# A change to a kernel

A Trainium2 kernel in raw Bass. Each change is traced through the code before it is run; then its result is given, and at the end why.

## The inputs

The reference program's inputs, by name, type and shape:

~~~text
x: float32 [4, 512, 256]
ctx_1024: float32 [4, 512, 256]
fside_BxSxS2_0: float32 [4, 512, 512]
mask_BxSxS2_ik1: int32 [4, 512, 512]
L0_attn_a_param: float32 [256]
L0_attn_w_in: float32 [8, 32, 32]
L0_attn_w_a: float32 [8, 32, 32]
L0_xattn_in_proj_w: float32 [768, 256]
L0_xattn_in_proj_b: float32 [768]
L0_xattn_out_w: float32 [256, 256]
L0_xattn_out_b: float32 [256]
L0_ffn_W_fc: float32 [1024, 256]
L0_ffn_b_fc: float32 [1024]
L0_ffn_A_fc: float32 [16, 256]
L0_ffn_B_fc: float32 [1024, 16]
L0_ffn_W_proj: float32 [256, 1024]
L0_ffn_b_proj: float32 [256]
L0_ffn_A_proj: float32 [16, 1024]
L0_ffn_B_proj: float32 [256, 16]
L1_attn_in_proj_weight: float32 [768, 256]
L1_attn_in_proj_bias: float32 [768]
L1_attn_out_proj_weight: float32 [256, 256]
L1_attn_out_proj_bias: float32 [256]
L1_xattn_wq_k: float32 [256, 256]
L1_xattn_wq_b: float32 [256]
L1_xattn_wk_k: float32 [256, 256]
L1_xattn_wk_b: float32 [256]
L1_xattn_wv_k: float32 [256, 256]
L1_xattn_wv_b: float32 [256]
L1_xattn_wo_k: float32 [256, 256]
L1_xattn_wo_b: float32 [256]
L1_ffn_g1: float32 [256]
L1_ffn_Wq: float32 [256, 256]
L1_ffn_Wdkv: float32 [256, 128]
L1_ffn_Wuk: float32 [128, 256]
L1_ffn_Wuv: float32 [128, 256]
L1_ffn_Wo: float32 [256, 256]
L1_ffn_g2: float32 [256]
L1_ffn_gate_w: float32 [256, 8]
L1_ffn_w1: float32 [8, 256, 512]
L1_ffn_w2: float32 [8, 512, 256]
~~~

## The kernel

This version passes the check below. Parts that the changes do not touch are left out, as marked.

~~~python
import concourse.bass as bass
from concourse import mybir
from contextlib import ExitStack
F32 = mybir.dt.float32
BF16 = mybir.dt.bfloat16
F16 = mybir.dt.float16
I32 = mybir.dt.int32
U32 = mybir.dt.uint32
ALU = mybir.AluOpType
ACT = mybir.ActivationFunctionType
AX = mybir.AxisListType
P = 128
NB, S, D = 4, 512, 256
H, HD = 16, 16
NT = S // P
NC = D // P
G, J = 4, 4
F = 1024
NF = F // P
R = 16
LAT = 128
NE, EH = 8, 512
NH = EH // P
BANK = 512
QSCALE = 0.25
LN_EPS, RMS_EPS = 1e-5, 1e-6
LORA_SCALING = 2.0
QMAX = 127.0
ROUND = 1.5 * 2.0 ** 23
NEG = -998244352.0
LOWEST = -3.0e38
RMAX = bass.bass_isa.ReduceOp.max
Q_PARTS = (0, 0, 1, 1, 0, 2)
K_PARTS = (0, 1, 0, 1, 2, 0)
ROWS = len(Q_PARTS) * HD
Q_SLOPE = ROWS
K_SLOPE = ROWS + 3
ALL_ROWS = ROWS + 9
CLAMPED = {h: (0 if h < 7 else 1 if h < 9 else 2, 2 if h % 2 == 0 else 1) for h in range(11)}
CLAMP_SCALE = 128.0
CLAMP_AT = {}
_at = 0
for _h, (_d, _n) in CLAMPED.items():
    CLAMP_AT[_h] = _at
    _at += _n * (S - _d * P)
CLAMP_COLS = _at
PACK = [
# ... lines 48 to 55 left out
for _name, _n in PACK:
    PACK_AT[_name] = (_at, _n)
    _at += _n
PACK_COLS = _at
FFN_AT = PACK_AT["fc"][0]
GATES_END = PACK_AT["l0_qb"][0]
QKV = 3 * NC * D
QKVO = QKV + NC * D
CONST = {"ident": 0, "tri_q": P, "tri_k": 2 * P, "clamp_ident": 3 * P}
CONST_COLS = 4 * P
BATCHES = ((0, 1), (2, 3))
TILES = [(2 * S * len(batch) - NE) // P + NE for batch in BATCHES]
WEIGHT_SLOTS = 3
GATHERS = 3
ROUTE, _at = {}, 0
for _name, _n in [("tri", P // 2), ("ones", P // 2), ("numbers", max(TILES)), ("one", NE)] + [
        (f"run{_k}", NE * NT * len(_batch)) for _k, _batch in enumerate(BATCHES)]:
    ROUTE[_name] = (_at, _n)
    _at += _n
ROUTE_COLS = _at
XIN_AT = GATES_END + ROUTE_COLS
GATHER_AT = XIN_AT + 2 * D
assert GATHER_AT + GATHERS * D <= PACK_AT["m_lat"][0]
WINDOW, ALIBI, MASKED, CAUSAL = range(4)
UNITS = 4 * NB
QUADS = {WINDOW: 1, ALIBI: NT, MASKED: NT, CAUSAL: NT}
S_BANKS = (0, 1, 2)
T_BANKS = (3, 4)
V_BANK = 5
SIDE_BANKS = (6, 7)
LATE_BANKS = S_BANKS + T_BANKS + (V_BANK,)
PROBS = 3
GROUPED = 2
MAXIMA = 4
def kind_of(u):
    return u // NB
def quads(u):
    return QUADS[kind_of(u)]
def seq_of(u):
    return u % NB
def corrections(h, q):
    first, n = CLAMPED.get(h, (NT, 0))
    return [(d, CLAMP_AT[h] + m * (S - first * P) + (d - first) * P) for d in range(first, q + 1) for m in range(n)]
def masked_on_tensor(n):
    return n < 2
FAMILY = {"RS": "LS", "RZ": "LZ"}
NORM_AFTER = {WINDOW: 1, ALIBI: 3, MASKED: 4}
def batch_of(b):
    return [k for k, batch in enumerate(BATCHES) if b in batch][0]
def norm_buffer(n):
    return {0: 0, 2: 0, 5: 0, 7: 2}.get(n, 1)
def streams():
    before, later, ops, score, turned, keys, grouped, values, recips, normal = ([] for _ in range(10))
    mask, loads, outs, routes, rows, experts, weights, sums, quant, ffn = ([] for _ in range(10))
    quant += [("LP", n, k) for n in range(2) for k in range(4)] + [("QM",), ("QS",)]
    quant += [("QZ", n, k) for n in range(2) for k in range(2)]
    loads += [("WS", 0)]
    for u in range(UNITS):
# ... lines 114 to 131 left out
        else:
# ... lines 133 to 135 left out
            if b == BATCHES[batch_of(b)][-1]:
                k = batch_of(b)
                n = TILES[k]
                routes += [("RB", k)] + [("SX", c, t) for c in BATCHES[k] for t in range(NT)]
                weights += [("EW", k, i, j) for i in range(n) for j in range(2)]
                rows += [("EX", k, i) for i in range(n)]
                experts += [("EH", k, 0), ("EU", k, 0), ("EH", k, 1)]
                for i in range(1, n):
# ... lines 144 to 166 left out
            values += [("C", u, g)]
            recips += [("R", u, g)]
        normal += [("N", u, 0), ("N", u, 1)]
    return [ops, turned, values, recips, normal, loads, outs, mask, weights, rows, before, later, routes, sums, grouped,
            keys, score, quant, ffn, experts]
SIDE_KINDS = ("LP", "GT", "TR", "LT", "QK", "VP", "OU", "UP", "DN", "HT", "RO", "RB", "EH", "EU", "ED")
FREES_SIDE = {"LP": "ACT", "GT": "ACT", "ZT": "ACT", "TR": "ACT", "LT": "ACT", "UP": "ACT", "HT": "ACT", "EH": "ACT", "ED": "ACT", "RB": "DVE",
              "QK": "DVE", "VP": "DVE", "OU": "DVE", "DN": "DVE", "RO": "DVE", "EU": "DVE"}
def side_items(st):
    if st[0] == "ZT":
        return [st, st]
    return [st] if st[0] in SIDE_KINDS and not (st[0] == "DN" and st[3] > 0) else []
def late(st):
    return st[0] in ("EH", "EU", "ED") and st[1] == len(BATCHES) - 1
def tile_at(k, i):
    return sum(TILES[:k]) + i
def tile_steps(kind, at):
    k = 0
    while at >= TILES[k]:
        at -= TILES[k]
        k += 1
    return (kind, k, at)
def parts_of(st, rings):
    kind, rest = st[0], st[1:]
    side = []
# ... lines 192 to 198 left out
    mm = 0.92
# ... lines 200 to 207 left out
    if kind in ("WL", "WO"):
# ... lines 209 to 236 left out
        src = {0: (("ZT", b), "ACT"), 1: (("OU", b, 1), "DVE"), 2: (("DN", b, 1, 3), "DVE"), 3: (("OU", NB + b, 1), "DVE"),
               4: (("OU", 2 * NB + b, 1), "DVE"), 7: (("CG", b, NT - 1), "DVE")}[n]
# ... lines 239 to 241 left out
        src = (("LZ", b, 4), "DVE") if n == 5 else (("OU", 3 * NB + b, 1), "DVE")
# ... lines 243 to 248 left out
        more = [(("TR", 3 * NB + b - 1, 1, 1), "PE") if b else (("UP", NB - 1, NF - 1), "PE")] if n == 5 else []
# ... lines 250 to 253 left out
        src = {(0, 1): ("LZ", b, 0), (1, 0): ("LZ", b, 1), (1, 1): ("LZ", b, 2), (2, 1): ("LZ", b, 3), (3, 1): ("RZ", b, 5)}[a, f]
# ... lines 255 to 263 left out
        more = [(("DN", b - 1, 1, 3), "PE")] if b else [(("QZ", 1, 1), "DVE")]
# ... lines 265 to 270 left out
        more = [(("QZ", 1, 1), "DVE")] if b == 0 else []
# ... lines 272 to 279 left out
        more = [(("WS", a), "DVE")] + ([(("CL", u), "SP")] if o and u and a in (WINDOW, MASKED) else [])
# ... lines 281 to 289 left out
        more = [(("LT", u), "ACT")] if a == CAUSAL else ([(("CL", u), "SP")] if u else []) if a != ALIBI else [(("TR", u, 1, 1), "ACT")]
# ... lines 291 to 294 left out
        more = [(("T", u - 1, 2 * h + 1, quads(u - 1) - 1, J - 1), "PE")] if u else []
# ... lines 296 to 302 left out
        more = ([(("MN", b, i - 1), "DVE")] if i else
                room.get(b, [(("V", 2 * NB + b - 2, G - 1, NT - 1), "PE"), (("S", 2 * NB + b - 2, G - 1, NT - 1, J - 1), "DVE")]))
# ... lines 305 to 313 left out
        more = [(("OP", u, g // 2), "SP")]
# ... lines 315 to 343 left out
        more = [(("M", u, g), "SP")]
# ... lines 345 to 353 left out
        slot = []
# ... lines 355 to 362 left out
        more = [(("ML", seq_of(u), 2), "SP")]
# ... lines 364 to 369 left out
        more = [(("T", u, g, s, J - 1), "ACT"), (("VP", u, 1), "DVE")]
# ... lines 371 to 379 left out
        more = [(("C", i // G, i % G), "SP"), (("R", i // G, i % G), "DVE")] if i >= 0 else []
# ... lines 381 to 392 left out
        more = [(("XB", u, 1), "POOL")] if a != CAUSAL else []
# ... lines 394 to 414 left out
    if kind == "SX":
        b, t = rest
        return [("POOL", 2.4, [(("RB", batch_of(b)), "DVE")], 1.3)]
    if kind in ("EW", "EX", "EH", "EU", "ED"):
        k, i = rest[:2]
        at = tile_at(k, i)
        if kind == "EW":
            room = [(tile_steps(("EU", "ED")[rest[2]], at - WEIGHT_SLOTS), "PE")] if at >= WEIGHT_SLOTS else []
            return [("SP", 1.0, [(("RB", k), "DVE"), (("V", 3 * NB - 1, G - 1, NT - 1), "PE")] + room, 1.6)]
        if kind == "EX":
            room = [(tile_steps("EH", at - 2), "PE")] if at > 1 else []
            return [("SP", 0.5, [(("SX", BATCHES[k][-1], NT - 1), "POOL")] + room, 0.6)]
        last = [(("S", UNITS - 1, G - 1, NT - 1, J - 1), "DVE"), (("C", UNITS - 1, G - 1), "ACT")] if late(st) else []
        if kind == "EH":
            return [("PE", 0.3, side + last + [(("EX", k, i), "SP")]), ("ACT", 0.4, [(tile_steps("EU", at - 2), "PE")] if at > 1 else [])]
        if kind == "EU":
            return [("PE", 2 * mm, side + last + [(("EW", k, i, 0), "SP"), (("EH", k, i), "ACT")]),
                    ("ACT", 0.65, [(tile_steps("ED", at - 2), "PE")] if at > 1 else []), ("DVE", 0.72, [])]
        return [("PE", 2 * mm, side + last + [(("EW", k, i, 1), "SP"), (("EU", k, i), "DVE")]),
                ("ACT", 0.45, [(tile_steps("ED", at - 2), "SP")] if at > 1 else []), ("SP", 0.5, [], 0.6)]
    if kind == "CG":
        b, t = rest
# ... lines 437 to 442 left out
    raise ValueError(kind)
HOP = 0.15
LANDING = 1.9
ATTENTION = ("S", "P", "M", "T", "E", "V", "C", "R", "N", "QK", "SL", "VP", "OP", "OU", "TR", "CL")
LAG = {"P": -29.7, "N": -1.4, "E": 3.7, "LT": -29.6, "VP": -13.3, "RZ": 1.2, "RA": -0.2, "ML": 8.0, "OP": 3.5, "XB":
       2.2, "CL": 1.2, "SQ": -16.4, "DC": -6.1, "ZT": -3.2, "DN": -7.7, "UP": 0.2, "AL": 3.5, "LP": 0.5, "SC": -3.0,
       "ST": -7.3, "QZ": 1.4, "GE": 1.1, "QK": -5.2, "ED": 0.6, "RC": 0.2, "EX": -1.6, "CG": 7.9, "QM": -5.8, "WL":
       4.7, "WO": 1.4, "RO": -0.6, ("P", 2): -1.4, ("OP", 0): -25.0, ("SL", 0): -6.1, "OU": 0.1, ("SL", 2): -2.1,
       ("C", 2): 0.8, ("C", 3): -29.0, ("E", 3): -29.2, ("C", 1): -21.7, ("OP", 3): -14.1, ("CL", 3): 5.7, "EW": -0.5,
       ("VP", 3): 3.9, ("TR", 2): 0.9, ("E", 2): -7.5, ("OP", 2): 2.6, ("OP", 1): 2.4, "HT": -0.5, ("M", 3): -0.7,
       ("CL", 1): -17.7, ("CL", 2): 9.6, ("TR", 3): -9.4, ("QK", 2): -18.9, ("P", 0): -1.7, "WS": -3.5, "RB": 0.1}
def lag(st):
    more = LAG.get((st[0], kind_of(st[1])), 0.0) if st[0] in ATTENTION else 0.0
    return LAG.get(st[0], 0.0) + more
def plan():
    strands = streams()
    heads = [0] * len(strands)
    rings = {"side": [], "late": [], "s": [], "t": [], "q": []}
    ready, free, order, pe_runs = {}, dict.fromkeys(("PE", "DVE", "ACT", "POOL", "SP", "DMA"), 0.0), [], []
    while True:
        best = None
        for i, strand in enumerate(strands):
            if heads[i] == len(strand):
                continue
            found = parts_of(strand[heads[i]], rings)
            needs = [key for part in found for key in part[2]]
            if any(key not in ready for key in needs):
                continue
            begin = max([free[found[0][0]]] + [ready[key] for key in found[0][2]]) + lag(strand[heads[i]])
            if best is None or begin < best[0] - 0.02:
                best = (begin, i, found)
        if best is None:
            break
        _, i, found = best
        st = strands[i][heads[i]]
        heads[i] += 1
        at = 0.0
        for engine, us, needs, *moved in found:
            at = max([at, free[engine]] + [ready[key] for key in needs]) + us
            if engine == "PE":
                pe_runs.append((len(order), free["PE"], at - us, at))
            free[engine] = at
            at += HOP
            if moved:
                free["DMA"] = max(at - 0.5 * us, free["DMA"]) + moved[0]
                at = max(at, free["DMA"]) + LANDING
            ready[st, engine] = at
        order.append(st)
        rings["late" if late(st) else "side"] += side_items(st)
        if st[0] == "S":
            rings["s"].append(st)
        if st[0] in ("M", "T"):
            rings["t"].append(st)
        if st[0] == "T" and st[4] == J - 1:
            rings["q"].append(st[1:4])
    left = [strand[heads[i]] for i, strand in enumerate(strands) if heads[i] < len(strand)]
    assert not left, left
    return order, ready, pe_runs
FILL_MM, FILL_SHARE, FILL_FROM, FILL_UPTO, FILL_WINDOW, FILL_BUSY = 0.056, 0.6, 0.4, 40, 3.4, 0.75
def next_of_rings(order):
    rings, items = {"s": [], "t": [], "side": [], "late": [], "v": []}, []
    for i, st in enumerate(order):
        if st[0] == "S":
            rings["s"].append((i, st))
        elif st[0] in ("M", "T"):
            rings["t"].append((i, st))
        elif st[0] == "V" and st[3] == 0:
            rings["v"].append((i, st))
        elif side_items(st):
            rings["late" if late(st) else "side"] += [(i, item) for item in side_items(st)]
    return rings
def fill(order, ready, pe_runs):
    rings, at = next_of_rings(order), dict.fromkeys(("s", "t", "side", "late", "v"), 0)
    ends = {"s": len(S_BANKS), "t": len(T_BANKS), "side": len(SIDE_BANKS), "late": len(LATE_BANKS), "v": 1}
    lp = [i for i, st in enumerate(order) if st[0] == "GT"][0]
    busy, out, done = [], [], 0
    for i, before, begin, end in pe_runs:
# ... lines 520 to 548 left out
ORDER = fill(_order, _ready, _runs)
COUNT, _n = {}, {}
for _st in ORDER:
    _k = FAMILY.get(_st[0], _st[0])
    _n[_k] = _n.get(_k, 0) + 1
    COUNT[_st] = _n[_k]
SIDE_ITEMS = [item for st in ORDER if not late(st) for item in side_items(st)]
SIDE_AT = {st: SIDE_ITEMS.index(st) for st in ORDER if side_items(st) and not late(st)}
LATE_ITEMS = [st for st in ORDER if late(st)]
LATE_AT = {st: i for i, st in enumerate(LATE_ITEMS)}
S_ITEMS = [st for st in ORDER if st[0] == "S"]
S_AT = {st: i for i, st in enumerate(S_ITEMS)}
T_ITEMS = [st for st in ORDER if st[0] in ("M", "T")]
T_AT = {st: i for i, st in enumerate(T_ITEMS)}
QUAD_ITEMS = [("V", u, g, s) for u in range(UNITS) for g in range(G) for s in range(quads(u))]
QUAD_AT = {st: i for i, st in enumerate(QUAD_ITEMS)}
NORMS = [st for st in ORDER if st[0] in ("LS", "RS")]
def nth(*st):
    return COUNT[st]
def norm_before(st):
    mine = [x for x in NORMS[:NORMS.index(st)] if norm_buffer(x[2]) == norm_buffer(st[2])]
    return mine[-1] if mine else None
class Tally:
    def __init__(self):
        self.count = 0
    def one(self):
        self.count += 1
        return 1
def decoder(nc, ins, out):
    ctx = ExitStack()
    with ctx:
        def sb(name, shape, dt=F32):
            return ctx.enter_context(nc.sbuf_tensor(name, shape, dt))
        def sem(name):
            return ctx.enter_context(nc.semaphore(name))
# ... lines 584 to 587 left out
        y2 = sb("y2", [P, NT, D])
        xt = sb("xt", [P, NC, S])
        ct = sb("ct", [P, NC, S])
        qs = sb("qs", [P, H, S], BF16)
        ks = sb("ks", [P, H, S], BF16)
        va = [sb(f"va{i}", [P, NT, H, 32]) for i in range(2)]
        ones = sb("ones", [P, 32])
        prob = sb("prob", [P, PROBS, J, S])
        rest = sb("rest", [P, NC, S])
        parts = sb("parts", [P, 2, 3, NC, S], BF16)
        oraw = [sb(f"oraw{i}", [P, S]) for i in range(2)]
        otc = sb("otc", [P, NC, S])
        rs = sb("rs", [P, S])
        rinv = sb("rinv", [P, S])
        sums = [sb(f"sums{i}", [P, J * S // P]) for i in range(2)]
# ... lines 603 to 621 left out
        place = sb("place", [P, 2, NB, NT], U32)
        share = sb("share", [P, 2, NB, NT])
        of_tile = sb("of_tile", [P, sum(TILES)], U32)
        ps = ctx.enter_context(nc.psum_tensor("ps", [P, 8 * BANK], F32))
        def bank(b):
            return ps[:, b * BANK:(b + 1) * BANK]
        def side_bank(*st, i=0):
            if late(st):
                return bank(LATE_BANKS[LATE_AT[st] % len(LATE_BANKS)])
            return bank(SIDE_BANKS[(SIDE_AT[st] + i) % len(SIDE_BANKS)])
        def score_bank(*st):
            return bank(S_BANKS[S_AT[st] % len(S_BANKS)])
        def key_bank(*st):
            return bank(T_BANKS[T_AT[st] % len(T_BANKS)])
        def w(name):
            at, n = PACK_AT[name]
            return pack[:, at:at + n] if at < FFN_AT else room_a[:, at - FFN_AT:at - FFN_AT + n]
        def w3(name, a):
            return w(name).rearrange("p (a n) -> p a n", a=a)
# ... lines 641 to 650 left out
        def masks(b):
            at = room_a if b % 2 == 0 else room_b
            neg = at[:, 0:1024].bitcast(BF16).rearrange("p (a s) -> p a s", a=NT)
            negt = at[:, 1024:2048].bitcast(BF16).rearrange("p (a s) -> p a s", a=NT)
            return neg, negt, at[:, 2048:4096].rearrange("p (a s) -> p a s", a=NT)
        slots = [room_a[:, 0:2048], room_a[:, 2048:4096], room_b[:, 0:2048]]
        w1 = [slot[:, 0:NC * EH].rearrange("p (c n) -> p c n", c=NC) for slot in slots]
        w2 = [slot[:, NC * EH:].rearrange("p (m n) -> p m n", m=NH) for slot in slots]
        eh = [room_b[:, 2048 + i * EH:2048 + (i + 1) * EH].rearrange("p (m s) -> p m s", m=NH) for i in range(2)]
        hx = [room_b[:, 3072 + i * D:3072 + (i + 1) * D].rearrange("p (c s) -> p c s", c=NC) for i in range(2)]
# ... lines 661 to 663 left out
        rank = ct[:, 1, :].rearrange("p (a n) -> p a n", a=2)
        def route(name):
            at, n = ROUTE[name]
            return pack[:, GATES_END + at:GATES_END + at + n]
        tri, all_ones = route("tri").bitcast(BF16), route("ones").bitcast(BF16)
        xs = [nc.dram_tensor(f"sorted_{k}", (n * P, D), F32, kind="Internal").ap() for k, n in enumerate(TILES)]
        ys = [nc.dram_tensor(f"expert_out_{k}", (n * P, D), F32, kind="Internal").ap() for k, n in enumerate(TILES)]
# ... lines 671 to 673 left out
        def weight(n):
            return wa[:, n * NC * D:(n + 1) * NC * D].rearrange("p (c n) -> p c n", c=NC)
# ... lines 676 to 681 left out
        Q_BIAS = {WINDOW: small[:, 8:10], ALIBI: small[:, 10:12], MASKED: small[:, 16:18]}
        K_BIAS = {WINDOW: w("l0_kb"), ALIBI: w("l1_kb"), MASKED: w("x_kb")}
        V_BIAS = {WINDOW: "l0_vb", ALIBI: "l1_vb", MASKED: "x_vb"}
        O_BIAS = {WINDOW: "l0_ob", ALIBI: "l1_ob", MASKED: "x_ob"}
# ... lines 686 to 695 left out
        s_op = [sem(f"operands_of_half_{h}_loaded") for h in range(2)]
        s_ml = [[sem(f"mask_{i}_of_{b}_loaded") for i in range(3)] for b in range(2)]
        s_e1 = [sem(f"expert_up_{i}_loaded") for i in range(WEIGHT_SLOTS)]
        s_e2 = [sem(f"expert_down_{i}_loaded") for i in range(WEIGHT_SLOTS)]
        s_consts = sem("routing_constants_loaded")
        s_zf = sem("places_zeroed")
        s_sx = [sem(f"batch_{k}_sorted") for k in range(len(BATCHES))]
        s_ex = [sem(f"sorted_tokens_{i}_loaded") for i in range(2)]
# ... lines 704 to 714 left out
        s_v = sem("vector_steps")
# ... lines 716 to 735 left out
        s_tr = sem("turned")
# ... lines 737 to 753 left out
        s_s = sem("scores_ready")
# ... lines 755 to 758 left out
        s_t = sem("key_major_ready")
        s_exp = sem("exp_done")
        s_e = sem("weighed")
        s_pv = sem("values_summed")
# ... lines 763 to 777 left out
        s_route = sem("places_ready")
        s_eh = sem("sorted_tokens_turned")
        s_hx = sem("sorted_tokens_copied")
        s_eu = sem("expert_up_product")
        s_th = sem("expert_tanh")
        s_es = sem("expert_silu")
        s_ed = sem("expert_down_product")
        s_edc = sem("expert_down_copied")
        s_ea = sem("expert_added")
        def side_freed(st):
            freed = {"LP": s_lpc, "GT": s_gate, "ZT": s_zc, "TR": s_xt, "LT": s_lat, "UP": s_hid, "HT": s_htc, "QK": s_f,
                     "VP": s_va, "OU": s_res, "DN": s_down, "RO": s_lg, "RB": s_rbc, "EH": s_hx, "EU": s_es, "ED": s_edc}[st[0]]
            return freed, DOWN[st[1:3]] if st[0] == "DN" else COUNT[st]
        DOWN = {st[1:3]: i + 1 for i, st in enumerate(x for x in ORDER if x[0] == "DN" and x[3] == 3)}
        def op_count(u, h):
            return 16 * 2 * len(Q_PARTS) * (u + 1)
        block = ctx.enter_context(nc.Block())
        @block.sync
        def _(sp):
# ... lines 797 to 811 left out
            for st in ORDER:
# ... lines 813 to 828 left out
                elif kind == "OP":
# ... lines 830 to 832 left out
                    if u:
                        sp.wait_ge(s_t, nth("T", u - 1, 2 * h + 1, quads(u - 1) - 1, J - 1))
                    heads = slice(H // 2 * h, H // 2 * (h + 1))
                    for o, dst, slots in ((1, ks, K_PARTS), (0, qs, Q_PARTS)):
                        for slot in range(len(slots)):
                            sp.dma_start(dst[slot * HD:(slot + 1) * HD, heads, :], parts[:, o, slots[slot], h, :]).then_inc(s_op[h], 16)
                    if u == NB:
                        sp.dma_start(qs[Q_SLOPE:Q_SLOPE + 3, heads, :], ins["q_rows"][:, heads, :]).then_inc(s_alibi[h], 16)
                elif kind == "ML":
                    b, i = st[1:]
# ... lines 843 to 846 left out
                    elif b == 1:
                        sp.wait_ge(s_s, nth("S", 2 * NB - 1, G - 1, NT - 1, J - 1))
                        sp.wait_ge(s_t, nth("T", 2 * NB - 1, G - 1, NT - 1, J - 1))
                    else:
                        sp.wait_ge(s_max, nth("S", 2 * NB + b - 2, G - 1, NT - 1, J - 1))
                        sp.wait_ge(s_pv, nth("V", 2 * NB + b - 2, G - 1, NT - 1))
                    dst, src = masks(b)[2], ("mask", "mask_t", "group")[i]
                    sp.dma_start(dst if i == 2 else dst.bitcast(I32), ins[src][b]).then_inc(s_ml[b % 2][i], 16)
                elif kind == "M":
                    u, g = st[1:]
                    at = Q_SLOPE + 6 if kind_of(u) == ALIBI else ROWS
                    sp.wait_ge(s_mc, nth("M", u, g))
                    sp.dma_start(qs[at:at + 3, J * g:J * g + J, :], mrow[g % 2][:, :]).then_inc(s_md[g % 2], 16)
                elif kind == "C":
                    u, g = st[1:]
                    i = g % 2
                    sp.wait_ge(s_oc, nth("C", u, g))
                    sp.dma_start(sums[i][:, :], oraw[i][HD:P:32, :]).then_inc(s_spread[i], 16)
                    if u:
                        sp.wait_ge(s_ou, nth("OU", u - 1, 1))
# ... lines 867 to 869 left out
                elif kind == "R":
# ... lines 871 to 874 left out
                    if before >= 0:
                        sp.wait_ge(s_o, nth("N", before // 2, before % 2))
                    sp.dma_start(rs[64 * i:64 * i + 64:HD, :], sums[i][:, :]).then_inc(s_rows[i], 16)
                elif kind == "ZF":
                    k = st[1]
                    sp.wait_ge(s_zero, 1)
                    sp.dma_start(xs[k].rearrange("(i p) n -> p i n", p=P), y2[:, 0:1, :].to_broadcast([P, TILES[k], D])).then_inc(s_zf, 16)
                elif kind == "RC":
                    sp.wait_ge(s_hid, nth("UP", NB - 1, NF - 1))
# ... lines 884 to 886 left out
                    sp.wait_ge(s_xb, nth("XB", 2 * NB - 1, 1))
                    sp.dma_start(pack[:, GATES_END:GATES_END + ROUTE_COLS], ins["route"]).then_inc(s_consts, 16)
                elif kind == "EW":
                    k, i, j = st[1:]
                    at = tile_at(k, i)
                    slot = at % WEIGHT_SLOTS
                    sp.wait_ge(s_route, k + 1)
                    if at >= WEIGHT_SLOTS:
                        sp.wait_ge(s_ed if j else s_eu, at - WEIGHT_SLOTS + 1)
                    else:
                        sp.wait_ge(s_max, nth("S", 3 * NB - 1, G - 1, NT - 1, J - 1))
                        sp.wait_ge(s_pv, nth("V", 3 * NB - 1, G - 1, NT - 1))
                    e = sp.value_load(of_tile[0:1, at:at + 1], min_val=0, max_val=NE - 1)
                    if j == 0:
                        sp.dma_start(w1[slot], ins["w1"][bass.ds(e, 1)].rearrange("o p c n -> (o p) c n")).then_inc(s_e1[slot], 16)
                    else:
                        sp.dma_start(w2[slot], ins["w2"][bass.ds(e, 1)].rearrange("o p m n -> (o p) m n")).then_inc(s_e2[slot], 16)
                elif kind == "EX":
                    k, i = st[1:]
                    at = tile_at(k, i)
                    sp.wait_ge(s_sx[k], 16 * 2 * NT * len(BATCHES[k]))
                    if at > 1:
                        sp.wait_ge(s_eh, at - 1)
# ... lines 910 to 921 left out
        def _(pe):
            def sum_of(dst, lhs_rhs):
                for i, (lhs, rhs) in enumerate(lhs_rhs):
                    ins_ = pe.matmul(dst, lhs, rhs, start=(i == 0), stop=(i == len(lhs_rhs) - 1))
                return ins_
            def turn(dst, src, c):
                for t in range(NT):
                    i = pe.transpose(dst[:, t * P:(t + 1) * P], src[:, t, c * P:(c + 1) * P], identf)
                return i
            a_fc, b_fc = lora[:, 0:D], lora[:, D:D + F]
            a_pr, b_pr = lora[:, D + F:D + 2 * F], lora[:, D + 2 * F:2 * D + 2 * F]
            for st in ORDER:
                kind = st[0]
# ... lines 935 to 958 left out
                elif late(st):
                    pe.wait_ge(s_max, nth("S", UNITS - 1, G - 1, NT - 1, J - 1))
                    pe.wait_ge(s_exp, nth("T", UNITS - 1, G - 1, NT - 1, J - 1))
                    pe.wait_ge(s_oc, nth("C", UNITS - 1, G - 1))
                for i in range(0 if late(st) else len(side_items(st))):
                    if SIDE_AT[st] + i >= len(SIDE_BANKS):
# ... lines 965 to 1086 left out
                elif kind in ("M", "T"):
# ... lines 1088 to 1109 left out
                    else:
# ... lines 1111 to 1120 left out
                        for m, (d, p) in enumerate(fixed):
                            width = S - d * P
                            col = CLAMP_AT[h] + p * width
                            i = pe.matmul(dst[:, (d + s) * P:S], clamp_ident, clamp[:, col:col + S - (d + s) * P],
                                          start=False, stop=(m == len(fixed) - 1))
                    i.then_inc(s_t, 1)
                elif kind == "V":
                    u, g, s = st[1:]
# ... lines 1129 to 1150 left out
                    else:
                        lo = s * P if a == CAUSAL else 0
                        for n in range(J):
                            i = pe.matmul(dst[32 * n:32 * n + 32, lo:S], v_in[:, s, J * g + n, :], prob[:, slot, n, lo:S],
                                          start=begins, stop=ends, tile_position=(0, 32 * n))
                    i.then_inc(s_pv, 1)
                elif kind == "OU":
                    u, v = st[1:]
# ... lines 1159 to 1193 left out
                elif kind == "EU":
                    k, i = st[1:]
                    at, dst = tile_at(k, i), side_bank(*st)
                    slot = at % WEIGHT_SLOTS
                    pe.wait_ge(s_hx, at + 1)
                    pe.wait_ge(s_e1[slot], 16 * (at // WEIGHT_SLOTS + 1))
                    for m in range(NH):
                        i_ = sum_of(dst[:, m * P:(m + 1) * P], [(w1[slot][:, n, m * P:(m + 1) * P], hx[at % 2][:, n, :]) for n in range(NC)])
                    i_.then_inc(s_eu, 1)
                elif kind == "ED":
                    k, i = st[1:]
                    at, dst = tile_at(k, i), side_bank(*st)
                    slot = at % WEIGHT_SLOTS
                    pe.wait_ge(s_es, at + 1)
                    pe.wait_ge(s_e2[slot], 16 * (at // WEIGHT_SLOTS + 1))
                    sum_of(dst[:, 0:D], [(eh[at % 2][:, m, :], w2[slot][:, m, :]) for m in range(NH)]).then_inc(s_ed, 1)
        @block.scalar
        def _(act):
            mine = Tally()
# ... lines 1213 to 1359 left out
        def _(pool):
            for i in range(2):
                pool.memset(va[i][:, :, :, :].rearrange("p t h n -> p (t h n)"), 1.0).then_inc(s_set, 1)
            pool.memset(ones[:, 0:HD], 0.0).then_inc(s_set, 1)
            pool.memset(ones[:, HD:32], 1.0).then_inc(s_set, 1)
            pool.memset(small[:, 14:15], 0.25).then_inc(s_set, 1)
            pool.memset(rs[:, :], 1.0).then_inc(s_set, 1)
            pool.wait_ge(s_const[1], 16)
            for st in ORDER:
                kind = st[0]
                if kind == "QM":
                    for n in range(2):
                        pool.wait_ge(s_amax, n + 1)
                        pool.partition_all_reduce(small[:, 20 + n:21 + n], small[:, 18 + n:19 + n], P, RMAX).then_inc(s_amaxall, 1)
                elif kind in ("LS", "RS"):
                    i_ = norm_buffer(st[2])
                    pool.wait_ge(s_var, COUNT[st])
                    pool.tensor_tensor(rstd[:, i_, :], ve[:, i_, :], half[:, :], ALU.pow).then_inc(s_rstd, 1)
                elif kind == "ZF" and st[1] == 0:
                    pool.wait_ge(s_quant, nth("QZ", 1, 1))
                    pool.memset(y2[:, 0, :], 0.0).then_inc(s_zero, 1)
                elif kind == "SX":
                    b, t = st[1:]
                    k = batch_of(b)
                    pool.wait_ge(s_zf, 16 * len(BATCHES))
                    pool.wait_ge(s_route, k + 1)
                    pool.wait_ge(s_norm, nth("RZ", b, 6))
                    for j in range(2):
                        pool.indirect_dma_start(xs[k][:, :], bass.IndirectOffsetOnAxis(place[:, j, b, t:t + 1], 0), h2[b][:, t, :],
                                                None).then_inc(s_sx[k], 16)
                elif kind == "CG":
                    b, t = st[1:]
                    k = batch_of(b)
                    for i in range(2):
                        pool.wait_ge(s_eo[i], 16 * ((sum(TILES[:k + 1]) + 1 - i) // 2))
                    if st == ("CG", BATCHES[0][0], 0):
                        pool.wait_ge(s_va, nth("VP", 3 * NB - 1, 1))
                    for j in range(2):
                        at = 2 * (nth("CG", b, t) - 1) + j
                        if at >= GATHERS:
                            pool.wait_ge(s_ea, at - GATHERS + 1)
                        pool.indirect_dma_start(gathered[at % GATHERS], None, ys[k][:, :], bass.IndirectOffsetOnAxis(place[:, j, b, t:t + 1], 0)
                                                ).then_inc(s_cg[at % GATHERS], 16)
                elif kind == "XB":
                    u, f = st[1:]
                    b = seq_of(u)
                    name = O_BIAS[kind_of(u)] if f else "proj_b"
                    pool.wait_ge(s_tr, nth("TR", u, f, 1))
                    pool.wait_ge(s_tr, nth("TR", u, f, 0))
                    pool.tensor_tensor(x[b][:, :, :], x[b][:, :, :], w(name).rearrange("p (a n) -> p a n", a=1).to_broadcast([P, NT, D]),
                                       ALU.add).then_inc(s_xb, 1)
        @block.vector
        def _(dve):
# ... lines 1413 to 1435 left out
            for st in ORDER:
# ... lines 1437 to 1657 left out
                elif kind == "RK":
# ... lines 1659 to 1672 left out
                        dve.tensor_tensor(r1, r1, w("before"), ALU.mult).then_inc(s_v, mine.one())
                    dve.wait_ge(s_v, mine.count)
                    dve.tensor_tensor(rank[:, 0, :], rank[:, 0, :], rank[:, 1, :], ALU.add).then_inc(s_v, mine.one())
                    dve.wait_ge(s_v, mine.count)
                    dve.tensor_reduce(lr, rank[:, 0, :].rearrange("p (a f) -> p a f", f=NE), AX.X, ALU.add).then_inc(s_v, mine.one())
                    dve.wait_ge(s_v, mine.count)
                    dve.wait_ge(s_rexp, nth("RA", b))
                    dve.tensor_scalar(chosen[:, b, :, :].rearrange("p t e -> p (t e)"), lr, 2.0, None, ALU.is_lt).then_inc(s_v, mine.one())
                    dve.scalar_tensor_tensor(lr, lr, 2.0, le, ALU.is_lt, ALU.mult).then_inc(s_v, mine.one())
                    dve.wait_ge(s_v, mine.count)
                    dve.tensor_reduce(gat[:, 1, :], lr.rearrange(te, t=NT), AX.X, ALU.add).then_inc(s_v, mine.one())
                    dve.wait_ge(s_v, mine.count)
                    dve.reciprocal(gat[:, 2, :], gat[:, 1, :]).then_inc(s_v, mine.one())
# ... lines 1686 to 1689 left out
                elif kind == "RB":
# ... lines 1691 to 1703 left out
                    dve.wait_ge(s_v, mine.count)
                    dve.tensor_tensor_scan(run, route(f"run{k}"), total, 0.0, ALU.mult, ALU.add).then_inc(s_v, mine.one())
                    dve.wait_ge(s_v, mine.count)
                    dve.tensor_tensor(total, run, total, ALU.subtract).then_inc(s_v, mine.one())
                    dve.tensor_scalar(many, run.rearrange(et, e=NE)[:, :, nt - 1], 1.0 / P, 0.5 - 0.5 / P, ALU.mult, ALU.add).then_inc(s_v, mine.one())
                    dve.wait_ge(s_v, mine.count)
                    dve.tensor_scalar(many, many, ROUND, None, ALU.add).then_inc(s_v, mine.one())
                    dve.wait_ge(s_v, mine.count)
                    dve.tensor_scalar(many, many, -ROUND, None, ALU.add).then_inc(s_v, mine.one())
                    dve.wait_ge(s_v, mine.count)
                    dve.tensor_tensor_scan(ends, route("one"), many, 0.0, ALU.mult, ALU.add).then_inc(s_v, mine.one())
                    dve.tensor_tensor(by_place.rearrange(te, e=NE), src[:, 0:n].rearrange(te, e=NE),
                                      total.rearrange(et, e=NE).rearrange("p e t -> p t e"), ALU.add).then_inc(s_rbc, 1)
                    dve.wait_ge(s_v, mine.count)
                    dve.tensor_tensor(first, ends, many, ALU.subtract).then_inc(s_v, mine.one())
                    dve.wait_ge(s_v, mine.count)
                    dve.wait_ge(s_rbc, k + 1)
# ... lines 1721 to 1724 left out
                    dve.wait_ge(s_v, mine.count)
                    dve.tensor_reduce(top, by_place.rearrange(te, e=NE), AX.X, ALU.max).then_inc(s_v, mine.one())
                    dve.tensor_reduce(both, by_place.rearrange(te, e=NE), AX.X, ALU.add).then_inc(s_v, mine.one())
                    dve.wait_ge(s_v, mine.count)
                    dve.tensor_tensor(low, both, top, ALU.subtract).then_inc(s_v, mine.one())
                    dve.wait_ge(s_v, mine.count)
                    for j, which in enumerate((top, low)):
                        dve.tensor_scalar(place[:, j, b0:bs[-1] + 1, :].rearrange("p b t -> p (b t)"), which, -1.0, None, ALU.add).then_inc(s_v, mine.one())
                        dve.tensor_tensor(eq.rearrange(te, e=NE), by_place.rearrange(te, e=NE),
                                          which.rearrange("p (t a) -> p t a", a=1).to_broadcast([P, nt, NE]), ALU.is_equal).then_inc(s_v, mine.one())
                        dve.wait_ge(s_v, mine.count)
                        dve.tensor_tensor(eq, eq, cb, ALU.mult).then_inc(s_v, mine.one())
                        dve.wait_ge(s_v, mine.count)
                        dve.tensor_reduce(share[:, j, b0:bs[-1] + 1, :].rearrange("p b t -> p (b t)"), eq.rearrange(te, e=NE), AX.X, ALU.add
                                          ).then_inc(s_v, mine.one())
                        dve.wait_ge(s_v, mine.count)
                    nk = TILES[k]
                    wide = rank[:, 0, 0:nk * NE]
                    dve.tensor_tensor(wide.rearrange("p (i e) -> p i e", e=NE),
                                      route("numbers")[:, 0:nk].rearrange("p (i a) -> p i a", a=1).to_broadcast([P, nk, NE]),
                                      ends.rearrange("p (a e) -> p a e", a=1).to_broadcast([P, nk, NE]), ALU.is_ge).then_inc(s_v, mine.one())
                    dve.wait_ge(s_v, mine.count)
                    tile_of = rank[:, 1, 0:nk]
                    dve.tensor_reduce(tile_of, wide.rearrange("p (i e) -> p i e", e=NE), AX.X, ALU.add).then_inc(s_v, mine.one())
                    dve.wait_ge(s_v, mine.count)
                    dve.tensor_scalar(of_tile[:, tile_at(k, 0):tile_at(k, nk)], tile_of, NE - 1.0, None, ALU.min).then_inc(s_route, 1)
                elif kind == "EU":
                    at = tile_at(*st[1:])
                    slot = eh[at % 2].rearrange("p m s -> p (m s)")
                    dve.wait_ge(s_th, at + 1)
                    dve.scalar_tensor_tensor(slot, slot, 1.0, side_bank(*st), ALU.add, ALU.mult).then_inc(s_es, 1)
                elif kind == "CG":
                    b, t = st[1:]
# ... lines 1758 to 1764 left out
def nth_of(st, kind):
    return [x for x in ORDER if x[0] == kind].index(st) + 1
def by_heads(np, v):
    a = v.reshape(v.shape[:-1] + (NC, H // NC, HD))
    return np.ascontiguousarray(np.swapaxes(a, -1, -2)).reshape(v.shape)
def lay_out(np, i):
    def rows(m):
        return np.ascontiguousarray(m.reshape(m.shape[0] // P, P, -1).transpose(1, 0, 2)).reshape(P, -1)
    def column(v):
        return np.ascontiguousarray(v.reshape(-1, P).T)
    def everywhere(v):
        return np.broadcast_to(v.reshape(1, -1), (P, v.size))
    def diagonal(m):
        out = np.zeros((NC, P, P), np.float32)
        for h in range(8):
            c, at = h // 4, 32 * (h % 4)
            out[c, at:at + 32, at:at + 32] = m[h]
        return np.ascontiguousarray(out.transpose(1, 0, 2)).reshape(P, NC * P)
    w0, b0 = i["L0_xattn_in_proj_w"], i["L0_xattn_in_proj_b"]
    w1, b1 = i["L1_attn_in_proj_weight"], i["L1_attn_in_proj_bias"]
# ... lines 1785 to 1810 left out
    def tiles(a):
        return np.ascontiguousarray(a.reshape(NB, a.shape[1] // P, P, a.shape[2]).transpose(0, 2, 1, 3))
# ... lines 1813 to 1817 left out
        "mask": tiles(i["mask_BxSxS2_ik1"]), "mask_t": tiles(i["mask_BxSxS2_ik1"].transpose(0, 2, 1)),
# ... lines 1819 to 1821 left out
def constants(np):
    bf16 = mybir.dt.np(BF16)
    def in_parts(v, count=3, dtype=bf16):
        out = []
        for _ in range(count):
            out.append(v.astype(dtype))
            v = (v - out[-1].astype(np.float32)).astype(np.float32)
        return out
# ... lines 1830 to 1832 left out
    one = np.ones((3, H, S), bf16)
# ... lines 1834 to 1843 left out
    const = np.concatenate([const, clamp_ident.view(bf16)], 1)
    ones = np.ones((P, P))
    route = {"tri": np.triu(ones, 1).astype(bf16).view(np.float32), "ones": ones.astype(bf16).view(np.float32),
             "numbers": np.broadcast_to(np.arange(max(TILES), dtype=np.float32), (P, max(TILES))), "one": np.ones((P, NE), np.float32)}
    for b, batch in enumerate(BATCHES):
        nt = NT * len(batch)
        route[f"run{b}"] = np.broadcast_to(np.where(np.arange(NE * nt) % nt, 1.0, 0.0).astype(np.float32), (P, NE * nt))
    return {"route": np.concatenate([route[name] for name in ROUTE], 1), "k_rows": k_rows, "one_rows": one, "q_rows": np.stack(in_parts(line)), "clamp": clamp, "const": const,
            "half": np.full((P, NT), -0.5, np.float32)}
def kernel(**inputs):
# ... lines 1854 to 1858 left out
    ins = {name: nc.dram_tensor(f"in_{name}", a.shape, mybir.dt.from_np(a.dtype), kind="ExternalInput").ap()
           for name, a in arrays.items()}
    out = nc.dram_tensor("out", (NB, P, NT, D), F32, kind="ExternalOutput").ap()
# ... lines 1862 to 1866 left out
~~~

## The check

Each version is built for the chip and then run in the instruction-level simulator with its race detector on. The run must end, and the outputs must be finite and agree with the reference within bounds. A version can fail by a data race, a semaphore race, a deadlock, NaN or inf, wrong values, a read of memory that it has not written, or a refusal by the build. The simulator fills memory that was never written with NaN and refuses most reads of bytes that still belong to an earlier tile. The race detector takes semaphore waits and drains, with what follows from them, as order. Queue order serves between TensorE's matmuls and transposes, except in the row-tile case below; on another engine it does not order a compute instruction's write after an earlier compute instruction's read, whatever the distance. It also counts as data races, when nothing orders them, two engines on one PSUM bank and 32-partition quadrant, reads included; two matmuls from different row tiles of one tiling mode into one bank and quadrant; and two Pool instructions in which different Q7 cores both read or both write the same 16 partitions, the cores being counted from each operand's start partition. A wait on an engine's compute instruction covers its earlier compute instructions. Most reads of SBUF or PSUM bytes last written under another tensor's name are refused, padding included.

## Change 1, to the kernel above

~~~diff
--- before.py
+++ after.py
@@ -66,9 +66,11 @@
 BATCHES = ((0, 1), (2, 3))
 TILES = [(2 * S * len(batch) - NE) // P + NE for batch in BATCHES]
 WEIGHT_SLOTS = 3
+KEPT_FROM = 10
+PACKED = 8
 GATHERS = 3
 ROUTE, _at = {}, 0
-for _name, _n in [("tri", P // 2), ("ones", P // 2), ("numbers", max(TILES)), ("one", NE)] + [
+for _name, _n in [("tri", P // 2), ("ones", P // 2), ("numbers", -(-max(TILES) // PACKED) * PACKED), ("powers", PACKED), ("one", NE)] + [
         (f"run{_k}", NE * NT * len(_batch)) for _k, _batch in enumerate(BATCHES)]:
     ROUTE[_name] = (_at, _n)
     _at += _n
@@ -106,7 +108,7 @@
     return {0: 0, 2: 0, 5: 0, 7: 2}.get(n, 1)
 def streams():
     before, later, ops, score, turned, keys, grouped, values, recips, normal = ([] for _ in range(10))
-    mask, loads, outs, routes, rows, experts, weights, sums, quant, ffn = ([] for _ in range(10))
+    mask, loads, outs, routes, rows, experts, weights, sums, quant, ffn, kept = ([] for _ in range(11))
     quant += [("LP", n, k) for n in range(2) for k in range(4)] + [("QM",), ("QS",)]
     quant += [("QZ", n, k) for n in range(2) for k in range(2)]
     loads += [("WS", 0)]
@@ -137,7 +139,7 @@
                 k = batch_of(b)
                 n = TILES[k]
                 routes += [("RB", k)] + [("SX", c, t) for c in BATCHES[k] for t in range(NT)]
-                weights += [("EW", k, i, j) for i in range(n) for j in range(2)]
+                weights += [("EW", k, i, j) for i in range(n) for j in range(2) if not j or tile_at(k, i) < KEPT_FROM]
                 rows += [("EX", k, i) for i in range(n)]
                 experts += [("EH", k, 0), ("EU", k, 0), ("EH", k, 1)]
                 for i in range(1, n):
@@ -167,7 +169,8 @@
             values += [("C", u, g)]
             recips += [("R", u, g)]
         normal += [("N", u, 0), ("N", u, 1)]
-    return [ops, turned, values, recips, normal, loads, outs, mask, weights, rows, before, later, routes, sums, grouped,
+    kept += [("EA", e) for e in range(NE)]
+    return [kept, ops, turned, values, recips, normal, loads, outs, mask, weights, rows, before, later, routes, sums, grouped,
             keys, score, quant, ffn, experts]
 SIDE_KINDS = ("LP", "GT", "TR", "LT", "QK", "VP", "OU", "UP", "DN", "HT", "RO", "RB", "EH", "EU", "ED")
 FREES_SIDE = {"LP": "ACT", "GT": "ACT", "ZT": "ACT", "TR": "ACT", "LT": "ACT", "UP": "ACT", "HT": "ACT", "EH": "ACT", "ED": "ACT", "RB": "DVE",
@@ -415,6 +418,9 @@
     if kind == "SX":
         b, t = rest
         return [("POOL", 2.4, [(("RB", batch_of(b)), "DVE")], 1.3)]
+    if kind == "EA":
+        last = (UNITS - 1, G - 1, NT - 1, J - 1)
+        return [("SP", 0.8, [(("T",) + last, "PE"), (("S",) + last, "PE")], 1.6)]
     if kind in ("EW", "EX", "EH", "EU", "ED"):
         k, i = rest[:2]
         at = tile_at(k, i)
@@ -430,7 +436,9 @@
         if kind == "EU":
             return [("PE", 2 * mm, side + last + [(("EW", k, i, 0), "SP"), (("EH", k, i), "ACT")]),
                     ("ACT", 0.65, [(tile_steps("ED", at - 2), "PE")] if at > 1 else []), ("DVE", 0.72, [])]
-        return [("PE", 2 * mm, side + last + [(("EW", k, i, 1), "SP"), (("EU", k, i), "DVE")]),
+        down = [(("EW", k, i, 1), "SP")] if at < KEPT_FROM else [(("EA", NE - 1), "SP")]
+        more = 0.0 if at < KEPT_FROM else 0.8 if at == KEPT_FROM or i % PACKED == 0 else 0.2
+        return [("PE", 2 * mm + more, side + last + down + [(("EU", k, i), "DVE")]),
                 ("ACT", 0.45, [(tile_steps("ED", at - 2), "SP")] if at > 1 else []), ("SP", 0.5, [], 0.6)]
     if kind == "CG":
         b, t = rest
@@ -443,6 +451,7 @@
     raise ValueError(kind)
 HOP = 0.15
 LANDING = 1.9
+EXPERTS = ("EW", "EX", "EH", "EU", "ED", "SX", "CG")
 ATTENTION = ("S", "P", "M", "T", "E", "V", "C", "R", "N", "QK", "SL", "VP", "OP", "OU", "TR", "CL")
 LAG = {"P": -29.7, "N": -1.4, "E": 3.7, "LT": -29.6, "VP": -13.3, "RZ": 1.2, "RA": -0.2, "ML": 8.0, "OP": 3.5, "XB":
        2.2, "CL": 1.2, "SQ": -16.4, "DC": -6.1, "ZT": -3.2, "DN": -7.7, "UP": 0.2, "AL": 3.5, "LP": 0.5, "SC": -3.0,
@@ -452,8 +461,11 @@
        ("VP", 3): 3.9, ("TR", 2): 0.9, ("E", 2): -7.5, ("OP", 2): 2.6, ("OP", 1): 2.4, "HT": -0.5, ("M", 3): -0.7,
        ("CL", 1): -17.7, ("CL", 2): 9.6, ("TR", 3): -9.4, ("QK", 2): -18.9, ("P", 0): -1.7, "WS": -3.5, "RB": 0.1}
 def lag(st):
-    more = LAG.get((st[0], kind_of(st[1])), 0.0) if st[0] in ATTENTION else 0.0
-    return LAG.get(st[0], 0.0) + more
+    if st[0] in ATTENTION:
+        return LAG.get(st[0], 0.0) + LAG.get((st[0], kind_of(st[1])), 0.0)
+    if st[0] in EXPERTS:
+        return LAG.get(st[0], 0.0) + LAG.get((st[0], batch_of(st[1]) if st[0] in ("SX", "CG") else st[1]), 0.0)
+    return LAG.get(st[0], 0.0)
 def plan():
     strands = streams()
     heads = [0] * len(strands)
@@ -588,8 +600,8 @@
         y2 = sb("y2", [P, NT, D])
         xt = sb("xt", [P, NC, S])
         ct = sb("ct", [P, NC, S])
-        qs = sb("qs", [P, H, S], BF16)
-        ks = sb("ks", [P, H, S], BF16)
+        of_expert = sb("of_expert", [P, H * S])
+        qs, ks = (of_expert[:, i * H * S // 2:(i + 1) * H * S // 2].bitcast(BF16).rearrange("p (h s) -> p h s", h=H) for i in range(2))
         va = [sb(f"va{i}", [P, NT, H, 32]) for i in range(2)]
         ones = sb("ones", [P, 32])
         prob = sb("prob", [P, PROBS, J, S])
@@ -622,6 +634,7 @@
         place = sb("place", [P, 2, NB, NT], U32)
         share = sb("share", [P, 2, NB, NT])
         of_tile = sb("of_tile", [P, sum(TILES)], U32)
+        packed = sb("packed", [P, len(BATCHES), -(-max(TILES) // PACKED)], U32)
         ps = ctx.enter_context(nc.psum_tensor("ps", [P, 8 * BANK], F32))
         def bank(b):
             return ps[:, b * BANK:(b + 1) * BANK]
@@ -697,6 +710,7 @@
         s_ml = [[sem(f"mask_{i}_of_{b}_loaded") for i in range(3)] for b in range(2)]
         s_e1 = [sem(f"expert_up_{i}_loaded") for i in range(WEIGHT_SLOTS)]
         s_e2 = [sem(f"expert_down_{i}_loaded") for i in range(WEIGHT_SLOTS)]
+        s_kept = sem("all_experts_loaded")
         s_consts = sem("routing_constants_loaded")
         s_zf = sem("places_zeroed")
         s_sx = [sem(f"batch_{k}_sorted") for k in range(len(BATCHES))]
@@ -901,6 +915,11 @@
                         sp.dma_start(w1[slot], ins["w1"][bass.ds(e, 1)].rearrange("o p c n -> (o p) c n")).then_inc(s_e1[slot], 16)
                     else:
                         sp.dma_start(w2[slot], ins["w2"][bass.ds(e, 1)].rearrange("o p m n -> (o p) m n")).then_inc(s_e2[slot], 16)
+                elif kind == "EA":
+                    e = st[1]
+                    sp.wait_ge(s_t, nth("T", UNITS - 1, G - 1, NT - 1, J - 1))
+                    sp.wait_ge(s_s, nth("S", UNITS - 1, G - 1, NT - 1, J - 1))
+                    sp.dma_start(of_expert[:, e * NH * D:(e + 1) * NH * D], ins["w2"][e].rearrange("p m n -> p (m n)")).then_inc(s_kept, 16)
                 elif kind == "EX":
                     k, i = st[1:]
                     at = tile_at(k, i)
@@ -1204,9 +1223,19 @@
                     k, i = st[1:]
                     at, dst = tile_at(k, i), side_bank(*st)
                     slot = at % WEIGHT_SLOTS
-                    pe.wait_ge(s_es, at + 1)
-                    pe.wait_ge(s_e2[slot], 16 * (at // WEIGHT_SLOTS + 1))
-                    sum_of(dst[:, 0:D], [(eh[at % 2][:, m, :], w2[slot][:, m, :]) for m in range(NH)]).then_inc(s_ed, 1)
+                    if at < KEPT_FROM:
+                        pe.wait_ge(s_es, at + 1)
+                        pe.wait_ge(s_e2[slot], 16 * (at // WEIGHT_SLOTS + 1))
+                        down = w2[slot]
+                    else:
+                        if at == KEPT_FROM or i % PACKED == 0:
+                            pe.wait_ge(s_route, k + 1)
+                            numbers = pe.value_load(packed[0:1, k, i // PACKED:i // PACKED + 1], min_val=0, max_val=NE ** PACKED - 1)
+                        expert = numbers // NE ** (i % PACKED) % NE
+                        down = of_expert.rearrange("p (e n) -> p e n", e=NE)[:, bass.ds(expert, 1), :].rearrange("p o (m n) -> p (o m) n", m=NH)
+                        pe.wait_ge(s_kept, 16 * NE)
+                        pe.wait_ge(s_es, at + 1)
+                    sum_of(dst[:, 0:D], [(eh[at % 2][:, m, :], down[:, m, :]) for m in range(NH)]).then_inc(s_ed, 1)
         @block.scalar
         def _(act):
             mine = Tally()
@@ -1738,16 +1767,23 @@
                         dve.tensor_reduce(share[:, j, b0:bs[-1] + 1, :].rearrange("p b t -> p (b t)"), eq.rearrange(te, e=NE), AX.X, ALU.add
                                           ).then_inc(s_v, mine.one())
                         dve.wait_ge(s_v, mine.count)
-                    nk = TILES[k]
-                    wide = rank[:, 0, 0:nk * NE]
+                    nk, ng = TILES[k], -(-TILES[k] // PACKED)
+                    wide = rank[:, 0, 0:ng * PACKED * NE]
                     dve.tensor_tensor(wide.rearrange("p (i e) -> p i e", e=NE),
-                                      route("numbers")[:, 0:nk].rearrange("p (i a) -> p i a", a=1).to_broadcast([P, nk, NE]),
-                                      ends.rearrange("p (a e) -> p a e", a=1).to_broadcast([P, nk, NE]), ALU.is_ge).then_inc(s_v, mine.one())
-                    dve.wait_ge(s_v, mine.count)
-                    tile_of = rank[:, 1, 0:nk]
+                                      route("numbers")[:, 0:ng * PACKED].rearrange("p (i a) -> p i a", a=1).to_broadcast([P, ng * PACKED, NE]),
+                                      ends.rearrange("p (a e) -> p a e", a=1).to_broadcast([P, ng * PACKED, NE]), ALU.is_ge).then_inc(s_v, mine.one())
+                    dve.wait_ge(s_v, mine.count)
+                    tile_of, scaled = rank[:, 1, 0:ng * PACKED], rank[:, 0, 0:ng * PACKED]
                     dve.tensor_reduce(tile_of, wide.rearrange("p (i e) -> p i e", e=NE), AX.X, ALU.add).then_inc(s_v, mine.one())
                     dve.wait_ge(s_v, mine.count)
-                    dve.tensor_scalar(of_tile[:, tile_at(k, 0):tile_at(k, nk)], tile_of, NE - 1.0, None, ALU.min).then_inc(s_route, 1)
+                    dve.tensor_scalar(of_tile[:, tile_at(k, 0):tile_at(k, nk)], tile_of[:, 0:nk], NE - 1.0, None, ALU.min).then_inc(s_v, mine.one())
+                    dve.scalar_tensor_tensor(scaled.rearrange("p (a i) -> p a i", i=PACKED), tile_of.rearrange("p (a i) -> p a i", i=PACKED), NE - 1.0,
+                                             route("powers").rearrange("p (a i) -> p a i", a=1).to_broadcast([P, ng, PACKED]), ALU.min, ALU.mult
+                                             ).then_inc(s_v, mine.one())
+                    dve.wait_ge(s_v, mine.count)
+                    dve.tensor_reduce(tile_of[:, 0:ng], scaled.rearrange("p (a i) -> p a i", i=PACKED), AX.X, ALU.add).then_inc(s_v, mine.one())
+                    dve.wait_ge(s_v, mine.count)
+                    dve.tensor_copy(packed[:, k, 0:ng], tile_of[:, 0:ng]).then_inc(s_route, 1)
                 elif kind == "EU":
                     at = tile_at(*st[1:])
                     slot = eh[at % 2].rearrange("p m s -> p (m s)")
@@ -1844,7 +1880,8 @@
     const = np.concatenate([const, clamp_ident.view(bf16)], 1)
     ones = np.ones((P, P))
     route = {"tri": np.triu(ones, 1).astype(bf16).view(np.float32), "ones": ones.astype(bf16).view(np.float32),
-             "numbers": np.broadcast_to(np.arange(max(TILES), dtype=np.float32), (P, max(TILES))), "one": np.ones((P, NE), np.float32)}
+             "numbers": np.broadcast_to(np.arange(ROUTE["numbers"][1], dtype=np.float32), (P, ROUTE["numbers"][1])),
+             "powers": np.broadcast_to(np.float32(NE) ** np.arange(PACKED, dtype=np.float32), (P, PACKED)), "one": np.ones((P, NE), np.float32)}
     for b, batch in enumerate(BATCHES):
         nt = NT * len(batch)
         route[f"run{b}"] = np.broadcast_to(np.where(np.arange(NE * nt) % nt, 1.0, 0.0).astype(np.float32), (P, NE * nt))
~~~

### Trace

1. The diff in order.
   - Constants: `KEPT_FROM = 10`, `PACKED = 8`. `ROUTE["numbers"]` goes from 23 to 24 columns, and a new `powers` takes 8.
   - `streams`: `EW` with j = 1 only for tiles below 10; a new strand of eight `EA` steps.
   - `parts_of`: costs and needs of `EA`; `ED` from tile 10 needs `EA 7`.
   - `lag`: extra keys for the expert kinds.
   - SBUF: `qs` and `ks` become views of `of_expert`; new `packed` [128, 2, 3] U32; new semaphore `s_kept`.
   - SP: `EA` loads w2[e] into `of_expert`.
   - PE: `ED` takes its moving operand from `of_expert` at a register offset.
   - DVE: the end of `RB` also builds `packed`, and `s_route` moves to the last copy.
   - `constants`: arrays for `numbers` and `powers`.

2. Sizes. `TILES` is (2·512·2 − 8)//128 + 8 = 15 + 8 = 23 for each batch, so tiles are 0..22 and 23..45, and `ng` = 3. `of_expert` has H·S = 8192 fp32 columns. One expert's w2 is NH·D = 4·256 = 1024 columns, and 8·1024 = 8192, so it fits exactly. `qs` is columns 0..4095 as BF16, 8192 elements = 16·512; `ks` is the other half. The old two tensors took the same 32 KiB. `packed` adds 24 bytes.

3. Route columns. 64 + 64 + 24 + 8 + 8 + 64 + 64 = 296 against 287. `XIN_AT` and `GATHER_AT` move by 9 columns. The guard is `assert GATHER_AT + GATHERS * D <= PACK_AT["m_lat"][0]`; PACK is left out, so that slack cannot be computed. The DMA writes `ROUTE_COLS` columns from an array concatenated in `for name in ROUTE` order, so `powers` lands where `route("powers")` reads it, under the same `s_consts` completion as `numbers`.

4. The DVE chain. `wide` is `rank[:, 0, 0:192]`, and each half of `rank` has 256 columns. `tile_of` is `rank[:, 1, 0:24]`. Does `scaled`, which aliases the start of `wide`, overwrite it while the reduce still reads? The reduce increments `s_v` and `dve.wait_ge(s_v, mine.count)` follows before the `scalar_tensor_tensor`; closed. The `of_tile` write and the `scalar_tensor_tensor` both only read `tile_of`, and their outputs are disjoint. Then a wait on both, the reduce from `scaled` (row 0) into `tile_of[:, 0:3]` (row 1), another wait, and the copy. The Trainium skill's VectorE page warns that DRAIN does not make a same-engine read-after-write safe; each dependent pair here has the semaphore.

5. Values. For a tile number i the count of `ends` ≤ i is 0..8, clipped to 7. Number 23, the padding, gives a legal digit too. The largest sum is 7·(1 + 8 + … + 8^7) = 8^8 − 1 = 16777215. The VectorE page says fp32 internal arithmetic is exact only below 2^24, and 16777215 is 2^24 − 1. Each product is a digit times a power of two, and every partial sum is an integer under the limit. Conversion to U32 is therefore exact, and base-8 digit i % 8 is tile i's expert.

6. `s_route`. It still receives one increment per batch, from the last instruction of the chain. SP's wait for k + 1 also covers the earlier `of_tile` write, which the DVE itself waited for through `s_v`. PE's wait covers `packed[:, k, :]` directly. Batch 1 writes `packed[:, 1, :]`, other bytes than batch 0's. The last read of `rank` is a subset of what the old last instruction read, and it carries the same semaphore.

7. PE loads by hand. At tile 10, k = 0 and i = 10: `at == KEPT_FROM`, so it loads `packed[0:1, 0, 1]`, tiles 8..15, with digit 10 % 8 = 2. Tiles 11..15 use digits 3..7. At i = 16 it loads group 2, and i = 22 uses digit 6. At tile 23, k = 1 and i = 0 load group 0; i = 8 and i = 16 load groups 1 and 2. The last tile, 45, uses digit 6 of group 2. Precedence makes the expression `(numbers // 8**(i % 8)) % 8`, so the expert is 0..7. No path reads `numbers` before a load, as `ED` steps follow their strand.

8. Operand legality. `down` is [128, 4, 256] with a register-held offset in the free dimension; dim 0 remains the partitions and each m is a contiguous 256 columns. The output `dst[:, 0:D]` is still half a bank. `value_load` with `bass.ds` is already used on SP; the Trainium skill does not say whether PE's register arithmetic has limits, nor how many registers 36 tiles take. No printed rule is broken.

9. Overwriting `qs` and `ks`. Does `EA` write while something reads them? SP waits `s_t` for T of unit 15, group 3, quad 3, j 3, and `s_s` for the corresponding S. These are the last of their kinds, and each wait covers earlier PE instructions. The writers, such as `s_op` loads and `M` rows through `s_md`, feed those same matmuls; the PE waits on them are in omitted lines. The printed lines do not settle whether every row's load is waited for there, though the values cannot be consumed correctly otherwise.

10. Names and initialisation. `qs`, `ks` and the experts all live under the name `of_expert`, so no read crosses tensor names. Every column of all 128 partitions is written by the eight loads before `pe.wait_ge(s_kept, 16 * NE)` passes. That wait asks for 128, the total of all eight DMAs, so no partial mix of increments can meet it; the DMA page's caution about shared counts is respected.

11. Weight slots after the removal. `s_e2[slot]` is waited for only for tiles 0..9: tile 9 has slot 0 and asks for 16·4 = 64, from loads 0, 3, 6, 9. `EW` j = 1 at tile 9 waits `s_ed` ≥ 7, which is tile 6. `EW` j = 0 continues through tile 45 with `s_eu`. The counts agree.

12. Deadlock. `ED` 10 of batch 0 must now come after the last T, so `EU` and `EH` behind it stall. Can unit 15 depend on it? `ORDER` comes from `plan`, which places a step only when its needs are `ready`; `EA` lists the last T and S, and `ED` lists `EA 7`. The runtime waits `s_t`, `s_s`, `s_kept` and `s_route` name steps placed earlier. Bank waits go through `SIDE_AT`, `LATE_AT`, `S_AT`, `T_AT` or `COUNT`, all built from `ORDER`. A circular need would trip `assert not left`. No printed need of S or T mentions an expert step, though the lines between are partly omitted.

13. `lag` falls back to 0.0 for the new pair keys, and `st[1]` is a batch for `EW`..`ED` and a sequence for `SX` and `CG`, as the code handles. `EA` has no entry and yields 0.0. Only order depends on this.

14. Weighing. The riskiest new access is the set of DMAs over `qs` and `ks`, closed by the waits on the last T and S; the reverse side is closed by the full count on `s_kept`. What remains is the unseen slack of the `m_lat` assertion, the nine-column shift over biases of unseen position, and register expressions on PE. The forecast is a pass, with a refusal by the build as the chief alternative.

Verdict before the run: it passes the check (chance of passing: 73 in 100).

### Result

The version passed the check.

## Why change 1 passed

A near version was refused by the build:

~~~text
AssertionError: a register-held lhsT / LDWEIGHTS address is not supported with float32 operands
  line 1914, in kernel: decoder(nc, ins, out)
  line 949, in decoder: @block.tensor
  line 1240, in _: i_ = sum_of(dst[:, m * P:(m + 1) * P], [(up[:, n, m * P:(m + 1) * P], hx[at % 2][:, n, :]) for n in range(NC)])
  line 953, in sum_of: ins_ = pe.matmul(dst, lhs, rhs, start=(i == 0), stop=(i == len(lhs_rhs) - 1))
~~~

From that version to this one (the hunks that bear on the fault; 8 others are left out):

~~~diff
--- before.py
+++ after.py
@@ -140,5 +140,5 @@
                 n = TILES[k]
                 routes += [("RB", k)] + [("SX", c, t) for c in BATCHES[k] for t in range(NT)]
-                weights += [("EW", k, i, j) for i in range(n) for j in range(2) if tile_at(k, i) < KEPT_FROM]
+                weights += [("EW", k, i, j) for i in range(n) for j in range(2) if not j or tile_at(k, i) < KEPT_FROM]
                 rows += [("EX", k, i) for i in range(n)]
                 experts += [("EH", k, 0), ("EU", k, 0), ("EH", k, 1)]
@@ -1225,18 +1215,8 @@
                     at, dst = tile_at(k, i), side_bank(*st)
                     slot = at % WEIGHT_SLOTS
-                    if at < KEPT_FROM:
-                        pe.wait_ge(s_hx, at + 1)
-                        pe.wait_ge(s_e1[slot], 16 * (at // WEIGHT_SLOTS + 1))
-                        up = w1[slot]
-                    else:
-                        if at == KEPT_FROM or i % PACKED == 0:
-                            pe.wait_ge(s_route, k + 1)
-                            numbers = pe.value_load(packed[0:1, k, i // PACKED:i // PACKED + 1], min_val=0, max_val=NE ** PACKED - 1)
-                        expert = EXPERT_OF[at] = numbers // NE ** (i % PACKED) % NE
-                        up = of_expert[:, bass.ds(expert, 1), 0:NC * EH].rearrange("p o (c n) -> p (o c) n", c=NC)
-                        pe.wait_ge(s_kept, 16 * 2 * NE)
-                        pe.wait_ge(s_hx, at + 1)
+                    pe.wait_ge(s_hx, at + 1)
+                    pe.wait_ge(s_e1[slot], 16 * (at // WEIGHT_SLOTS + 1))
                     for m in range(NH):
-                        i_ = sum_of(dst[:, m * P:(m + 1) * P], [(up[:, n, m * P:(m + 1) * P], hx[at % 2][:, n, :]) for n in range(NC)])
+                        i_ = sum_of(dst[:, m * P:(m + 1) * P], [(w1[slot][:, n, m * P:(m + 1) * P], hx[at % 2][:, n, :]) for n in range(NC)])
                     i_.then_inc(s_eu, 1)
                 elif kind == "ED":
@@ -1244,11 +1224,16 @@
                     at, dst = tile_at(k, i), side_bank(*st)
                     slot = at % WEIGHT_SLOTS
-                    pe.wait_ge(s_es, at + 1)
                     if at < KEPT_FROM:
+                        pe.wait_ge(s_es, at + 1)
                         pe.wait_ge(s_e2[slot], 16 * (at // WEIGHT_SLOTS + 1))
                         down = w2[slot]
                     else:
-                        expert = EXPERT_OF[at]
-                        down = of_expert[:, bass.ds(expert, 1), NC * EH:].rearrange("p o (m n) -> p (o m) n", m=NH)
+                        if at == KEPT_FROM or i % PACKED == 0:
+                            pe.wait_ge(s_route, k + 1)
+                            numbers = pe.value_load(packed[0:1, k, i // PACKED:i // PACKED + 1], min_val=0, max_val=NE ** PACKED - 1)
+                        expert = numbers // NE ** (i % PACKED) % NE
+                        down = of_expert.rearrange("p (e n) -> p e n", e=NE)[:, bass.ds(expert, 1), :].rearrange("p o (m n) -> p (o m) n", m=NH)
+                        pe.wait_ge(s_kept, 16 * NE)
+                        pe.wait_ge(s_es, at + 1)
                     sum_of(dst[:, 0:D], [(eh[at % 2][:, m, :], down[:, m, :]) for m in range(NH)]).then_inc(s_ed, 1)
         @block.scalar
~~~

The change could most easily have broken at the build, in the operand role given to the register-held address. In `sum_of`, `pe.matmul(dst, lhs, rhs, ...)` takes the first of each pair as lhsT. The Trainium skill's TensorE page calls lhsT the stationary operand, loaded by LDWEIGHTS, and rhs the moving one.

The refused version selected w1 by register: `up = of_expert[:, bass.ds(expert, 1), 0:NC * EH]...`, then passed `up[:, n, m * P:(m + 1) * P]` first. The message names that line and states the rule: "a register-held lhsT / LDWEIGHTS address is not supported with float32 operands". `up` there is a view of `of_expert`; its allocation in that version is not printed, but the message gives the operands as float32.

This version keeps w1 at static addresses. `if not j or tile_at(k, i) < KEPT_FROM` still loads w1 for all 46 tiles, and EU reads `w1[slot]`. Only w2 is chosen by register, and in `[(eh[at % 2][:, m, :], down[:, m, :]) for m in range(NH)]` it is the second of the pair, while `eh` is static. The build accepts a register-held float32 rhs, as the pass shows. The rule comes from the message.

On a chip. No chip run of this version is shown, and a pass in the simulator leaves that open.

The trace in hindsight. The forecast was right. Step 8 came nearest: step 1 had called `down` the moving operand, and step 8 checked its shape and register-held offset. Neither said that the role decides legality, so the near miss of a register-held lhsT went unseen.

Recounted: 296 columns against 287, 8·1024 = 8192, 7·(1 + 8 + … + 8^7) = 16777215 = 2^24 − 1, `s_kept` 128, tile 9 asking for 64, 36 tiles from 10 to 45.

The pass settles step 8's doubt about PE register arithmetic, steps 3 and 14's about the `m_lat` assertion and the shifted columns, and, for the checker, the waits in steps 9 and 12. Steps 3, 9 and 12 leaned partly on left-out lines.

To carry over. When a change selects a float32 matmul operand through a register, check whether it lands as lhsT or as rhs: this builder refuses a register-held float32 lhsT and accepted a register-held rhs here.
